# A change to a kernel

A Trainium2 kernel in raw Bass for eight cores. Each change is traced through the code before it is run; then its result is given, and at the end why.

## The inputs

The reference program's inputs, by name, type and shape, before any split over the cores:

~~~text
L0_attn_x: float32 [16, 1024, 256]
L0_attn_W_ret: float32 [256, 256]
L0_attn_b_ret: float32 [256]
L0_attn_ln1_scale: float32 [256]
L0_attn_ln1_bias: float32 [256]
L0_attn_W1: float32 [256, 1024]
L0_attn_b1: float32 [1024]
L0_attn_W2: float32 [1024, 256]
L0_attn_b2: float32 [256]
L0_attn_ln2_scale: float32 [256]
L0_attn_ln2_bias: float32 [256]
L0_ffn_W_fc: float32 [1024, 256]
L0_ffn_ln_w: float32 [1024]
L0_ffn_ln_b: float32 [1024]
L0_ffn_W_proj: float32 [256, 1024]
~~~

## The kernel

This version passes the check below. Parts that the changes do not touch are left out, as marked.

~~~python
from contextlib import ExitStack
import concourse.bass as bass
from concourse import mybir
F32 = mybir.dt.float32
F16 = mybir.dt.float16
U32 = mybir.dt.uint32
ALU = mybir.AluOpType
ACT = mybir.ActivationFunctionType
AX_X = mybir.AxisListType.X
P = 128
H = 256
F = 1024
KC = H // P
FC = F // P
TILES = 4
TOK = TILES * P
HALF = 512
NG = 4
LAG, LAG2 = 3, 3
EARLY, EARLY1 = 2, 1
SQ = 3
WARM_START, WARM_X0, WARM_PARTS, WARM_RET, WARM_SUMS, WARM_XHAT, WARM_LAST, WARM_X2 = 11, 9, 5, 7, 2, 2, 12, 3
NORM_SCALE = 2.0 ** 10
PART_SCALE = 2.0 ** 14
GATE_SCALE = 2.0 ** 6
EPS = 1e-5
# ... lines 27 to 30 left out
N_COLUMNS = _next
ROWS = ("s1", "bias1", "b2", "s2", "bias2")
S_RET, S_W1, S_W1_RAW, S_B1, S_BIAS1, S_W2, S_LNW, S_LNB = range(8)
S_GELU = S_W1_RAW
X0T_AT, GATES_AT, STAT1_AT, RET_AT, X2T_AT = 1, 3, 2, 5, 6
VARIANCE_AT, FINISH_AT, STATX_AT = 4, 7, 2
XHAT_AT, STATZ_AT = 2, 7
X0T0_AT, GATES0_AT, STATX0_AT = 3, 4, 3
X1_FIRST_AT, STAT1_FIRST_AT, STATX1_AT = 2, 3, 6
BIAS_FIRST = 2
BY_VECTOR = 3
LAG_LAST, X2_LAST_AT, UP_LAST_AT, LAG_END = 6, 1, 3, 4
def preln_retention_ffn_ternary_kernel(nc, x, W_ret, W1, W2, W_fcT, W_projT, columns, b_rows, out):
    B, S, _ = x.shape
    BLOCKS = B * S // TOK
    assert S == 2 * TOK and BLOCKS == 4
    LAST = BLOCKS - 1
    X1_BY_VECTOR = (0, LAST)
    x_flat = x.rearrange("b s d -> (b s) d")
    out_flat = out.rearrange("b s d -> (b s) d")
    with ExitStack() as ctx:
        def sb(name, shape, dt=F32):
            return ctx.enter_context(nc.sbuf_tensor(name, shape, dt))
        def sem(name):
            return ctx.enter_context(nc.semaphore(name))
# ... lines 56 to 63 left out
        bret_half, b1_full, gate_col = sb("bret_half", [P, KC]), sb("b1_full", [P, FC]), sb("gate_col", [P, FC])
        rows = sb("rows", [P, len(ROWS), H])
        cs_row, bp_row = sb("cs_row", [P, H]), sb("bp_row", [P, H])
        def column(name):
            return cols[:, slice(*COLUMNS[name])]
        s1_row, hbias_row, b2_row, s2_row, bias2_row = (rows[:, n] for n in range(len(ROWS)))
        ident, ones = sb("ident", [P, P]), sb("ones", [P, P])
# ... lines 71 to 81 left out
        ret_scale, w1_scale, w2_scale, gate_back, lnb_back = (
            sb(n, [P, 1]) for n in ("ret_scale", "w1_scale", "w2_scale", "gate_back", "lnb_back"))
        lnb_scaled, rest = sb("lnb_scaled", [P, FC]), sb("rest", [P, 2 * FC])
        x_in, x_bias = sb("x_in", [P, 2, TILES, H]), sb("x_bias", [P, 2, TILES, H])
        x0, hs, xhat = sb("x0", [P, TILES, H]), sb("hs", [P, TILES, H]), sb("xhat", [P, TILES, H])
        h_res = sb("h_res", [P, 2, TILES, H])
        z = sb("z", [P, TILES, H])
        x1, x2 = sb("x1", [P, 2, TILES, H]), sb("x2", [P, TILES, H])
        y = sb("y", [P, 2, TILES, H])
        g2 = sb("g2", [P, FC, TOK])
        square = sb("square", [P, SQ, TOK])
        g_sum = sb("g_sum", [P, 2, TOK])
        x0T_hi, x0T_lo = sb("x0T_hi", [P, KC, TOK], F16), sb("x0T_lo", [P, KC, TOK], F16)
        xhT_hi, xhT_lo = sb("xhT_hi", [P, KC, TOK], F16), sb("xhT_lo", [P, KC, TOK], F16)
        x2T_hi, x2T_lo = sb("x2T_hi", [P, KC, TOK], F16), sb("x2T_lo", [P, KC, TOK], F16)
        tanh, ret = sb("tanh", [P, KC, TOK]), sb("ret", [P, 2, KC, TOK])
        g1T_hi, g1T_lo = sb("g1T_hi", [P, FC, TOK], F16), sb("g1T_lo", [P, FC, TOK], F16)
        g2T_hi, g2T_lo = sb("g2T_hi", [P, FC, TOK], F16), sb("g2T_lo", [P, FC, TOK], F16)
        scratch = [g2[:, 4 * n:4 * n + 4].rearrange("p c n -> p (c n)") for n in range(2)]
        w2_raw = x1[:].rearrange("p s t n -> p (s t) n")
        w1_junk = y[:].rearrange("p s t n -> p s (t n)")
        w1_product = y[:].rearrange("p s t n -> p s (t n)")[:, 1]
        w2_junk = g2T_hi[:].rearrange("p c n -> p (c n)").bitcast(F32)
        parts = g2T_lo[:].rearrange("p c n -> p (c n)")[:, 0:FC * P].rearrange("p (c m) -> p c m", m=P)
        part_rows = square[:, 0, 0:H]
        pick_cs, pick_bp = square[:, 1, 0:P], square[:, 1, P:2 * P]
        LN = ("x", "h", "z", "1")
        bn = {n: sb(f"bn_{n}", [P, TILES, 6]) for n in LN}
# ... lines 110 to 115 left out
        acc = [ctx.enter_context(nc.psum_tensor(f"acc{j}", [P, 2, H], F32)) for j in range(2)]
        ring = [ctx.enter_context(nc.psum_tensor(f"ring{j}", [P, HALF], F32)) for j in range(NG)]
        front = [ctx.enter_context(nc.psum_tensor(f"front{j}", [P, HALF], F32)) for j in range(2)]
# ... lines 119 to 147 left out
        xhat_ready, hmul_done, hres_ready = sem("xhat_ready"), sem("hmul_done"), sem("hres_ready")
        xh_transposed, xh_hi, xh_lo = sem("xh_transposed"), sem("xh_hi"), sem("xh_lo")
        up1, gelu1, g1_hi, g1_lo = sem("up1"), sem("gelu1"), sem("g1_hi"), sem("g1_lo")
        down1, z_ready = sem("down1"), sem("z_ready")
        zn_done, zmul_done, z_shifted, x1_ready = (sem(n) for n in ("zn_done", "zmul_done", "z_shifted", "x1_ready"))
        x2_ready, x1b_ready, gback_ready = sem("x2_ready"), sem("x1b_ready"), sem("gback_ready")
        x2_transposed, x2_hi, x2_lo = sem("x2_transposed"), sem("x2_hi"), sem("x2_lo")
        up2, gelu2 = sem("up2"), sem("gelu2")
        g2_hi, g2_lo, squared = sem("g2_hi"), sem("g2_lo"), sem("squared")
        g_added, sq_added = sem("g_added"), sem("sq_added")
        g_totals, sq_totals, g_means, g_diff = (
            sem(n) for n in ("g_totals", "sq_totals", "g_means", "g_diff"))
        down2, centred, y_ready = sem("down2"), sem("centred"), sem("y_ready")
        moved = sem("moved")
        x0_first, x2_first = sem("x0_first"), sem("x2_first")
        block = ctx.enter_context(nc.Block())
        def nth(b, per, n):
            return b * per + n
        def x0t_at(k):
            return X0T0_AT if k == 0 else X0T_AT
        def gates_at(k):
            return GATES0_AT if k == 0 else GATES_AT
        def stat1_at(k):
            return STAT1_FIRST_AT if k == 1 else STAT1_AT
        def store_tiles(b):
            return 1 if b == LAST else 2
        def statx_at(k):
            return {0: STATX0_AT, 1: STATX1_AT}.get(k, STATX_AT)
        def early(k):
            return 0 if k == LAST else EARLY
        def runs(b):
            return 0 <= b < BLOCKS
        def loads_of(b):
            return 16 * (b // 2) if b % 2 == 0 else 16 * (b // 2 + 1)
        def add_chunk(engine, b, n, c, src, slots, done, added):
            engine.wait_ge(done, nth(b, FC, c + 1))
            if c > 1:
                engine.wait_ge(added, nth(b, FC - 1, c - 1))
            engine.tensor_tensor(g_sum[:, n], src[:, 0] if c == 1 else g_sum[:, n], src[:, c % slots], ALU.add)\
                .then_inc(added, 1)
        @block.sync
        def _(sp):
            def tokens(flat, b, first=0, tiles=TILES):
                return flat[b * TOK + first * P:b * TOK + (first + tiles) * P, :].rearrange("(t p) d -> p t d", p=P)
            def load(b):
                sp.dma_start(x_in[:, b % 2], tokens(x_flat, b)).then_inc(x_loaded[b % 2], 16)
            def weight(dst, src, name):
                sp.dma_start(dst, src.rearrange("(c p) d -> p c d", p=P)).then_inc(loaded[name], 16)
            for j in range(2):
                sp.dma_start(x_in[:, 0, 2 * j:2 * j + 2], tokens(x_flat, 0, 2 * j, 2)).then_inc(x_first[j], 16)
            weight(wret_raw[:], W_ret, "W_ret")
            weight(w1_raw[:], W1, "W1")
            load(1)
            weight(w2_raw, W2, "W2")
            weight(wfc_raw[:], W_fcT, "W_fc")
            sp.dma_start(rows[:].rearrange("p n d -> p (n d)"), b_rows.partition_broadcast(P))\
                .then_inc(loaded["rows"], 16)
            weight(wproj_raw[:], W_projT, "W_proj")
            for k in range(-1, BLOCKS + 2):
                if runs(k + 3) and runs(k + 1):
                    sp.wait_ge(xbias_ready, nth(k + 1, 1, 1))
                    load(k + 3)
                if runs(k - 2):
                    b = k - 2
                    step = store_tiles(b)
                    for t in range(0, TILES, step):
                        sp.wait_ge(y_ready, nth(b, TILES, t + step))
                        sp.dma_start(tokens(out_flat, b, t, step), y[:, b % 2, t:t + step])\
                            .then_inc(y_stored[b % 2], 16)
            for n, s in enumerate(y_stored):
                sp.wait_ge(s, sum(16 * TILES // store_tiles(b) for b in range(n, BLOCKS, 2)))
        @block.gpsimd
        def _(pool):
            pool.memset(warm[:], 1.0).then_inc(constants, 1)
            pool.memset(ones[:], 1.0).then_inc(constants, 1)
            pool.memset(ident[:], 0.0).then_inc(constants, 1)
            pool.wait_ge(constants, 3)
# ... lines 225 to 233 left out
            def inverse_root(n, b):
                pool.wait_ge(st_ready[n], nth(b, 1, 1))
                pool.tensor_tensor(rstd[n][:], var_eps[n][:], expo[:], ALU.pow).then_inc(rs_done[n], 1)
                pool.wait_ge(rs_done[n], nth(b, 1, 1))
            def normalise(dst, src, n, done, first=0):
                for t in range(first, TILES):
                    last = pool.tensor_scalar(dst[:, t], src[:, t], neg_mean[n][:, t:t + 1],
                                              rstd[n][:, t:t + 1], ALU.add, ALU.mult)
                last.then_inc(done, 1)
            def over_tiles(row):
                return row[:, None, :].to_broadcast([P, TILES, H])
            def w1_low(half):
                cut = slice(half * F // 2, (half + 1) * F // 2)
                pool.tensor_scalar(w1_product[:, cut], w1_raw[:, 1, cut], w1_inv[:, 1:2], None, ALU.mult)\
                    .then_inc(w1_product_done, 1)
                pool.wait_ge(w1_product_done, half + 1)
                pool.wait_ge(w1_hi_done, KC)
                pool.tensor_tensor(w1_lo[:, 1, cut], w1_product[:, cut], w1_hi[:, 1, cut], ALU.subtract)\
                    .then_inc(w1_lo_rest, 1)
            def gate_roots(b):
                inverse_root("g", b)
                pool.tensor_scalar(g_back[:], rstd["g"][:], gate_back[:, 0:1], None, ALU.mult)\
                    .then_inc(gback_ready, 1)
            def add_bias(b):
                pool.tensor_tensor(x_bias[:, b % 2], x_in[:, b % 2], over_tiles(bias2_row), ALU.add)\
                    .then_inc(xbias_ready, 1)
            def first_bias(b):
                pool.wait_ge(st_ready["x"], nth(b, 1, 1))
                add_bias(b)
            def residual(b):
                pool.wait_ge(xhat_ready, nth(b, 1, 1))
                pool.tensor_tensor(h_res[:, b % 2], xhat[:], over_tiles(s1_row), ALU.mult).then_inc(hmul_done, 1)
                pool.wait_ge(hmul_done, nth(b, 1, 1))
                pool.tensor_tensor(h_res[:, b % 2], h_res[:, b % 2], over_tiles(hbias_row), ALU.add)\
                    .then_inc(hres_ready, 1)
            def step(k):
                if runs(k - 1):
                    b = k - 1
                    if b != LAST:
                        inverse_root("1", b)
                        normalise(x2, x1[:, b % 2], "1", x2_ready)
# ... lines 275 to 291 left out
                    inverse_root("x", k + 2)
                    normalise(x0, x_in[:, k % 2], "x", x0_ready)
                if k == 0:
                    inverse_root("z", k)
                if runs(k + 1) and k > 1:
                    residual(k + 1)
                if k == LAST:
                    inverse_root("z", k)
                if runs(k - 1):
                    if k == BLOCKS:
                        pool.wait_ge(sq_totals, nth(k - 2, 1, 1))
                    for c in range(1, FC):
                        add_chunk(pool, k - 1, 1, c, square, SQ, squared, sq_added)
                        if k == LAST and c == FC // 2 - 1:
                            inverse_root("1", k)
                            normalise(x2, x1[:, k % 2], "1", x2_ready, BY_VECTOR)
                        if k == BLOCKS and c == 2:
                            gate_roots(k - 2)
                if runs(k) and k not in X1_BY_VECTOR:
                    inverse_root("z", k)
                    normalise(x1[:, k % 2], z, "z", zn_done)
                    pool.wait_ge(zn_done, k)
# ... lines 314 to 341 left out
        def _(act):
            act.dma_start(cols[:], columns).then_inc(loaded["cols"], 16)
            act.wait_ge(constants, 2)
            act.activation(warm_act[:], ones[:, 0:1], ACT.Gelu_apprx_tanh)
            def high_parts(b, dst, transposed, done):
                for m in range(KC):
                    act.wait_ge(transposed, nth(b, KC, m + 1))
                    act.activation(dst[:, m], front[m][:], ACT.Copy).then_inc(done, 1)
            def gates_tanh(b):
                for m in range(KC):
                    act.wait_ge(gates_ready, nth(b, KC, m + 1))
                    act.activation(tanh[:, m], front[m][:], ACT.Tanh, bias=bret_half[:, m:m + 1],
                                   scale=ret_scale[:, 0:1]).then_inc(tanh_ready, 1)
            def abs_sums(n):
                act.wait_ge(loaded[("W_fc", "W_proj")[n]], 16)
                act.activation(scratch[n], (wfc_raw, wproj_raw)[n][:].rearrange("p c d -> p (c d)"), ACT.Abs,
                               accum_out=abs_sum[:, n:n + 1]).then_inc(sums_abs, 1)
            def w2_high(half):
                cut = slice(half * FC // 2, (half + 1) * FC // 2)
                act.activation(w2_hi[:, cut], w2_raw[:, cut], ACT.Copy, scale=part_inv[:, S_W2:S_W2 + 1])\
                    .then_inc(w2_hi_done, 1)
            def gelu_second(b, c):
                act.wait_ge(up2, nth(b, FC, c + 1))
                if b == LAST:
                    act.wait_ge(g_added, nth(b - 1, FC - 1, max(c, 1)))
                    act.wait_ge(g2_lo, nth(b - 1, FC, c + 1))
                act.activation(g2[:, c], ring[c % NG][:], ACT.Gelu, scale=1.0 / NORM_SCALE).then_inc(gelu2, 1)
            def squares(b, c):
                if c >= SQ:
                    act.wait_ge(sq_added, nth(b, FC - 1, max(c - SQ, 1)))
                elif b == LAST:
                    act.wait_ge(sq_added, nth(b - 1, FC - 1, FC - 1))
                act.activation(square[:, c % SQ], g2[:, c], ACT.Square).then_inc(squared, 1)
            def product_out(b):
                act.wait_ge(y_stored[b % 2], 2 * 16 * (b // 2))
                act.wait_ge(down2, nth(b, 1, 1))
                for j in range(2):
                    act.activation(y[:, b % 2, 2 * j:2 * j + 2].rearrange("p t d -> p (t d)"),
                                   acc[j][:].rearrange("p t d -> p (t d)"), ACT.Copy).then_inc(moved, 1)
            def gelu_and_high(k, c):
                g = ring[c % NG]
                act.wait_ge(up1, nth(k, FC, c + 1))
                act.activation(g[:], g[:], ACT.Gelu_apprx_tanh, bias=b1_full[:, c:c + 1],
                               scale=w1_scale[:, 0:1]).then_inc(gelu1, 1)
                act.wait_ge(gelu1, nth(k, FC, c + 1))
                act.activation(g1T_hi[:, c], g[:], ACT.Copy, scale=part_inv[:, S_GELU:S_GELU + 1])\
                    .then_inc(g1_hi, 1)
            def step(k):
                for c in range(FC):
                    if runs(k):
                        gelu_and_high(k, c)
                    if k == 0 and c == 0:
                        w2_high(1)
                    if c == x0t_at(k) and runs(k + 1):
                        high_parts(k + 1, x0T_hi, x0_transposed, x0_hi)
                    if c == gates_at(k) and runs(k + 1):
                        gates_tanh(k + 1)
                    if c == X2T_AT and runs(k - 1) and k != BLOCKS:
                        high_parts(k - 1, x2T_hi, x2_transposed, x2_hi)
                b = k - 1
                if runs(b):
                    gelu_second(b, 0)
                for c in range(FC):
                    if runs(b):
                        if c + 1 < FC:
                            gelu_second(b, c + 1)
                        act.wait_ge(gelu2, nth(b, FC, c + 1))
                        act.activation(g2T_hi[:, c], g2[:, c], ACT.Copy, scale=gate_col[:, c:c + 1])\
                            .then_inc(g2_hi, 1)
                        for n in (() if (b, c) == (LAST, FC - 2) else (c - 1, c) if (b, c) == (LAST, FC - 1) else (c,)):
                            squares(b, n)
                    if k == BLOCKS and c == 0:
                        product_out(k - 2)
                    if k == LAST and c == FC - 3:
                        high_parts(k, x2T_hi, x2_transposed, x2_hi)
                    if c == (0 if k == 0 else XHAT_AT) and runs(k + 1):
                        high_parts(k + 1, xhT_hi, xh_transposed, xh_hi)
            act.wait_ge(loaded["W_ret"], 16)
            act.activation(square[:, 0], wret_raw[:].rearrange("p c n -> p (c n)"), ACT.Square,
                           accum_out=sq_sum[:, S_RET:S_RET + 1]).then_inc(sums_ret, 1)
            act.wait_ge(ret_scaled, 1)
            act.activation(wret_hi[:], wret_raw[:], ACT.Copy, scale=part_inv[:, S_RET:S_RET + 1])\
                .then_inc(wret_hi_done, 1)
            high_parts(0, x0T_hi, x0_transposed, x0_hi)
# ... lines 426 to 447 left out
        def _(dve):
            count = [0]
            def go(instruction):
                count[0] += 1
                instruction.then_inc(dve_setup, 1)
            def settle():
                dve.wait_ge(dve_setup, count[0])
            def link(instruction):
                go(instruction)
                settle()
            def small_columns():
# ... lines 459 to 465 left out
                link(dve.tensor_tensor(sq_sum[:, S_LNW:S_LNB + 1], small[:, 2:4], small[:, 2:4], ALU.mult))
            def power_roots(n, squares):
                link(dve.tensor_scalar(sq_all[:, n], squares, 2.0 ** -120, 4.0, ALU.max, ALU.mult))
                link(dve.tensor_scalar(root[:, n].bitcast(U32), sq_all[:, n].bitcast(U32), 1, 0x7F800000,
                                       ALU.logical_shift_right, ALU.bitwise_and))
                link(dve.reciprocal(ipow2[:, n], root[:, n]))
            def powers(n, done, value):
                dve.tensor_scalar(part_inv[:, n], ipow2[:, n], PART_SCALE * 2.0 ** -64, None, ALU.mult)\
                    .then_inc(done, 1)
                link(dve.tensor_scalar(pow2[:, n], root[:, n], 2.0 ** 64, None, ALU.mult))
                dve.wait_ge(done, value)
            def retention_scale():
                dve.wait_ge(totals_ret, 1)
                power_roots(slice(S_RET, S_RET + 1), ring[0][:, 0:1])
                powers(slice(S_RET, S_RET + 1), ret_scaled, 1)
                dve.tensor_scalar(ret_scale[:], pow2[:, S_RET:S_RET + 1], 0.5 / (NORM_SCALE * PART_SCALE), None,
                                  ALU.mult).then_inc(ret_scaled, 1)
            def retention_low():
                dve.wait_ge(wret_hi_done, 1)
                dve.scalar_tensor_tensor(wret_lo[:], wret_raw[:], part_inv[:, S_RET:S_RET + 1], wret_hi[:],
                                         ALU.mult, ALU.subtract).then_inc(wret_lo_done, 1)
            def w1_squares():
                dve.wait_ge(sums_w1, KC)
                link(dve.tensor_tensor(w1s_sq[:], w1_sq[:], s1_sq[:], ALU.mult))
                for n, src in ((S_W1, w1s_sq), (S_W1_RAW, w1_sq)):
                    dve.tensor_reduce(out=sq_sum[:, n:n + 1], in_=src[:], axis=AX_X, op=ALU.add)\
                        .then_inc(squares_w1, 1)
            def w1_root():
                dve.wait_ge(totals_w1, 1)
                power_roots(slice(S_W1, S_W1 + 1), ring[2][:, 0:1])
            def w1_scales():
                powers(slice(S_W1, S_W1 + 1), w1_scaled, 1)
                dve.tensor_scalar(w1_inv[:], column("s1"), part_inv[:, S_W1:S_W1 + 1], None, ALU.mult)\
                    .then_inc(w1_scaled, 1)
                link(dve.tensor_scalar(w1_scale[:], pow2[:, S_W1:S_W1 + 1], 1.0 / (NORM_SCALE * PART_SCALE), None,
                                       ALU.mult))
            def w1_low():
                dve.wait_ge(w1_hi_done, 1)
                dve.scalar_tensor_tensor(w1_lo[:, 0], w1_raw[:, 0], w1_inv[:, 0:1], w1_hi[:, 0],
                                         ALU.mult, ALU.subtract).then_inc(w1_lo_done, 1)
            def hidden_sums():
                go(dve.tensor_copy(sq_all[:, S_W1_RAW:S_BIAS1 + 1], ring[2][:, 1:4]))
                go(dve.tensor_copy(w1s_total[:], ring[2][:, 0:1]))
            def hidden_scales():
# ... lines 510 to 518 left out
                dve.wait_ge(b1_products, 1)
                dve.tensor_tensor(b1_full[:], b1_sums, column("b1"), ALU.add).then_inc(b1_ready, 1)
            def thresholds():
                dve.wait_ge(totals_abs, 1)
                dve.tensor_scalar(thr[:], abs_sums_all, 0.5 / (H * F), 0.5e-6, ALU.mult, ALU.add)\
                    .then_inc(abs_read, 1)
                dve.wait_ge(abs_read, 1)
                dve.tensor_scalar(nthr[:], thr[:], -1.0, None, ALU.mult).then_inc(nthr_ready, 1)
# ... lines 527 to 535 left out
            def w2_low(half):
                dve.wait_ge(w2_hi_done, half + 1)
                cut = slice(half * FC // 2, (half + 1) * FC // 2)
                dve.scalar_tensor_tensor(w2_lo[:, cut], w2_raw[:, cut], part_inv[:, S_W2:S_W2 + 1], w2_hi[:, cut],
                                         ALU.mult, ALU.subtract).then_inc(w2_lo_done, 1)
            def bias_rows():
                dve.wait_ge(loaded["rows"], 16)
                dve.tensor_scalar(s1_row, s1_row, 1.0 / NORM_SCALE, None, ALU.mult).then_inc(rows_ready, 1)
                dve.tensor_tensor(hbias_row, hbias_row, b2_row, ALU.add).then_inc(rows_ready, 1)
            def below():
                dve.wait_ge(sums_abs, 2)
                dve.tensor_scalar(scratch[1], wproj_raw[:].rearrange("p c d -> p (c d)"), nthr[:, 1:2], None,
                                  ALU.is_lt).then_inc(below_done[1], 1)
            def ternary(n, half):
                raw, dst = ((wfc_raw, qfc), (wproj_raw, qproj))[n]
                cut = slice(half * raw.shape[1] // 2, (half + 1) * raw.shape[1] // 2)
                flat, flat_dst = (t[:, cut].rearrange("p c d -> p (c d)") for t in (raw, dst))
                dve.wait_ge(below_done[n], 1)
                dve.scalar_tensor_tensor(flat_dst, flat, thr[:, n:n + 1], scratch[n][:, half * F:(half + 1) * F],
                                         ALU.is_gt, ALU.subtract).then_inc(ternary_done, 1)
# ... lines 556 to 570 left out
            def copy_parts():
                dve.wait_ge(part_sums, 1)
                dve.tensor_copy(part_rows, ring[2][:, 0:H]).then_inc(parts_copied, 1)
            def ternary_rows():
                dve.wait_ge(part_totals, 1)
                dve.tensor_copy(cs_row[:], ring[3][:, 0:H]).then_inc(ternary_rows_ready, 1)
                dve.tensor_scalar(bp_row[:], ring[3][:, H:2 * H], lnb_back[:, 0:1], None, ALU.mult)\
                    .then_inc(ternary_rows_ready, 1)
# ... lines 579 to 581 left out
            def aggregate(n, b, var_scale, eps):
                dve.wait_ge(bn_done[n], nth(b, 1, 1))
                for t in range(TILES):
                    last = dve.bn_aggr(mv[n][:, t], bn[n][:, t])
                last.then_inc(mv_done[n], 1)
                dve.wait_ge(mv_done[n], nth(b, 1, 1))
                dve.tensor_scalar(neg_mean[n][:], mv[n][:, :, 0], -1.0, None, ALU.mult)
                dve.tensor_scalar(var_eps[n][:], mv[n][:, :, 1], var_scale, eps, ALU.mult, ALU.add)\
                    .then_inc(st_ready[n], 1)
            def moments(n, src):
                for t in range(TILES):
                    last = dve.bn_stats(bn[n][:, t], src[:, t])
                last.then_inc(bn_done[n], 1)
            def statistics(n, b, src, var_scale, eps):
                moments(n, src)
                aggregate(n, b, var_scale, eps)
            def moments_x(b):
                dve.wait_ge(x_loaded[b % 2], loads_of(b))
                moments("x", x_in[:, b % 2])
            def aggregate_x(b):
                if b > 0:
                    dve.wait_ge(x0_ready, nth(b - 1, 1, 1))
                aggregate("x", b, NORM_SCALE ** -2, EPS * NORM_SCALE ** -2)
            def normalise(b, dst, src, n, done, tiles=TILES):
                dve.wait_ge(rs_done[n], nth(b, 1, 1))
                for t in range(tiles):
                    last = dve.tensor_scalar(dst[:, t], src[:, t], neg_mean[n][:, t:t + 1],
                                             rstd[n][:, t:t + 1], ALU.add, ALU.mult)
                last.then_inc(done, 1)
            def low_parts(b, dst_hi, dst_lo, hi_done, lo_done):
                for m in range(KC):
                    dve.wait_ge(hi_done, nth(b, KC, m + 1))
                    dve.tensor_tensor(dst_lo[:, m], front[m][:], dst_hi[:, m], ALU.subtract).then_inc(lo_done, 1)
            def scan(b, chunks=range(KC)):
                for m in chunks:
                    dve.wait_ge(tanh_ready, nth(b, KC, m + 1))
                    dve.tensor_tensor_scan(ret[:, b % 2, m], halves[:], tanh[:, m],
                                           -2.0 if b % 2 == 0 else ret[:, 0, m, TOK - 1:TOK],
                                           ALU.mult, ALU.add).then_inc(scan_ready, 1)
            def residual_in(b):
                for j in range(2):
                    dve.wait_ge(ret_back, nth(b, 2, j + 1))
                    dve.scalar_tensor_tensor(hs[:, 2 * j:2 * j + 2].rearrange("p t d -> p (t d)"),
                                             front[j][:], NORM_SCALE / 4,
                                             x0[:, 2 * j:2 * j + 2].rearrange("p t d -> p (t d)"),
                                             ALU.mult, ALU.add).then_inc(hs_ready, 1)
                dve.wait_ge(hs_ready, nth(b, 2, 2))
                statistics("h", b, hs, NORM_SCALE ** -2, EPS)
            def gate_means(b):
                dve.wait_ge(g_totals, nth(b, 1, 1))
                dve.tensor_scalar(neg_mean_g[:], front[0][:, 0:TILES], -1.0 / F, None, ALU.mult).then_inc(g_means, 1)
                dve.wait_ge(g_means, nth(b, 2, 1))
                dve.tensor_tensor(mean2[:], neg_mean_g[:], neg_mean_g[:], ALU.mult).then_inc(g_means, 1)
            def centre(b, first=0, tiles=TILES):
                if first == 0:
                    dve.wait_ge(g_means, nth(b, 2, 2))
                    if b >= 2:
                        dve.wait_ge(y_stored[b % 2], 2 * 16 * (b // 2))
                    dve.wait_ge(down2, nth(b, 1, 1))
                    if b == LAST - 1:
                        dve.wait_ge(moved, 2)
                for t in range(first, first + tiles):
                    last = dve.scalar_tensor_tensor(y[:, b % 2, t], cs_row[:], neg_mean_g[:, t:t + 1],
                                                    y[:, b % 2, t] if b == LAST - 1 else acc[t // 2][:, t % 2],
                                                    ALU.mult, ALU.add)
                if first + tiles == TILES:
                    last.then_inc(centred, 1)
            def finish(b):
                gate_means(b)
                centre(b)
            def variance_g(b):
                dve.wait_ge(sq_totals, nth(b, 1, 1))
                dve.wait_ge(g_means, nth(b, 2, 2))
                dve.scalar_tensor_tensor(mean_sq[:], front[1][:, 0:TILES], 1.0 / F, mean2[:], ALU.mult, ALU.subtract)\
                    .then_inc(g_diff, 1)
                dve.wait_ge(g_diff, nth(b, 1, 1))
                dve.tensor_scalar(var_eps["g"][:], mean_sq[:], EPS, EPS, ALU.add, ALU.max).then_inc(st_ready["g"], 1)
            def finish_out(b, j):
                dve.wait_ge(gback_ready, nth(b, 1, 1))
                dve.wait_ge(x1b_ready, nth(b, 1, 1))
                dve.wait_ge(centred, nth(b, 1, 1))
                for t in (2 * j, 2 * j + 1):
                    dve.scalar_tensor_tensor(y[:, b % 2, t], y[:, b % 2, t], g_back[:, t:t + 1],
                                             x1[:, b % 2, t], ALU.mult, ALU.add).then_inc(y_ready, 1)
            def add_gates(b, c):
                add_chunk(dve, b, 0, c, g2, FC, gelu2, g_added)
            def low_gates(b, c):
                dve.wait_ge(g2_hi, nth(b, FC, c + 1))
                dve.scalar_tensor_tensor(g2T_lo[:, c], g2[:, c], gate_col[:, c:c + 1],
                                         g2T_hi[:, c], ALU.mult, ALU.subtract).then_inc(g2_lo, 1)
            def first_out(k):
                dve.wait_ge(hres_ready, nth(k, 1, 1))
                for j in range(2):
                    dve.wait_ge(down1, nth(k, 2, j + 1))
                    dve.scalar_tensor_tensor(z[:, 2 * j:2 * j + 2], acc[j][:], w2_scale[:, 0:1],
                                             h_res[:, k % 2, 2 * j:2 * j + 2], ALU.mult, ALU.add)\
                        .then_inc(z_ready, 1)
            def statistics_z(k):
                dve.wait_ge(z_ready, nth(k, 2, 2))
                statistics("z", k, z, 1.0, EPS)
            def statistics_1(k):
                dve.wait_ge(x1_ready, nth(k, 1, 1))
                statistics("1", k, x1[:, k % 2], NORM_SCALE ** -2, EPS * NORM_SCALE ** -2)
            def first_normalised(k):
                x1_k = x1[:, k % 2]
                dve.wait_ge(st_ready["z"], nth(k, 1, 1))
                for t in range(TILES):
                    last = dve.scalar_tensor_tensor(x1_k[:, t], z[:, t], neg_mean["z"][:, t:t + 1], s2_row,
                                                    ALU.add, ALU.mult)
                last.then_inc(z_shifted, 1)
                dve.wait_ge(z_shifted, X1_BY_VECTOR.index(k) + 1)
                dve.wait_ge(rs_done["z"], nth(k, 1, 1))
                dve.wait_ge(xbias_ready, nth(k, 1, 1))
                for t in range(TILES):
                    last = dve.scalar_tensor_tensor(x1_k[:, t], x1_k[:, t], rstd["z"][:, t:t + 1],
                                                    x_bias[:, k % 2, t], ALU.mult, ALU.add)
                last.then_inc(x1_ready, 1)
            def last_stretch(k):
                b, x1_k = k - 1, x1[:, k % 2]
                statistics_z(k)
                low_gates(b, 0)
                first_normalised(k)
                statistics_1(k)
                low_gates(b, 1)
                add_gates(b, 1)
                normalise(k, x2, x1_k, "1", x2_first, BY_VECTOR)
                low_gates(b, 2)
                low_gates(b, 3)
                low_parts(k, x2T_hi, x2T_lo, x2_hi, x2_lo)
                for c in range(4, FC):
                    low_gates(b, c)
                    add_gates(b, c - 2)
            def last_block(b):
                add_gates(b - 1, 6)
                add_gates(b - 1, 7)
                low_gates(b, 0)
                gate_means(b - 1)
                centre(b - 1)
                variance_g(b - 1)
                for c in range(1, FC):
                    if c > 1:
                        add_gates(b, c - 1)
                    low_gates(b, c)
                    if c == 5:
                        finish_out(b - 1, 0)
                add_gates(b, FC - 1)
                finish_out(b - 1, 1)
                gate_means(b)
                centre(b, 0, 1)
                variance_g(b)
                centre(b, 1, TILES - 1)
                for j in range(2):
                    finish_out(b, j)
            def step(k):
                if runs(k - 2):
# ... lines 737 to 764 left out
                if k == 0:
                    low_parts(1, xhT_hi, xhT_lo, xh_hi, xh_lo)
                    copy_parts()
                first_out(k)
                if k == LAST:
                    last_stretch(k)
                else:
                    for c in range(FC):
                        if runs(k - 1):
                            if c > 0:
                                add_gates(k - 1, c)
                            low_gates(k - 1, c)
                        if c == XHAT_AT and runs(k + 1) and k > 0:
                            low_parts(k + 1, xhT_hi, xhT_lo, xh_hi, xh_lo)
                        if c == STATZ_AT:
                            statistics_z(k)
                if k == 0:
                    ternary_rows()
            small_columns()
            for j in range(2):
                dve.wait_ge(x_first[j], 16)
# ... lines 786 to 813 left out
        def _(pe):
            def keep_warm(n, bank=acc[0][:].rearrange("p t d -> p (t d)")):
                for j in range(n):
                    pe.matmul(bank, warm[:, 0:P], warm[:], start=True, stop=True)
            def transposes(src, done):
                for m in range(KC):
                    for t in range(TILES):
                        last = pe.transpose(front[m][:, t * P:(t + 1) * P], src[:, t, m * P:(m + 1) * P], ident[:])
                    last.then_inc(done, 1)
            def over_partitions(dst, src, done):
                pe.matmul(dst, ones[:], src, start=True, stop=True).then_inc(done, 1)
            def bias_products(c0, c1):
                for c in range(c0, c1):
                    for kc in range(KC):
                        last = pe.matmul(b1_sums[:, c:c + 1], w1_raw[:, kc, c * P:(c + 1) * P],
                                         column("bias1")[:, kc:kc + 1], start=(kc == 0), stop=(kc == KC - 1))
                if c1 == FC:
                    last.then_inc(b1_products, 1)
            def products(dst, parts, first=True, last=True, **kw):
                for n, (lhsT, rhs) in enumerate(parts):
                    mm = pe.matmul(dst, lhsT, rhs, start=first and n == 0, stop=last and n == len(parts) - 1, **kw)
                return mm
# ... lines 836 to 845 left out
            def retention_back(b):
                for m in range(KC):
                    pe.wait_ge(scan_ready, nth(b, KC, m + 1))
                    for t in range(TILES):
                        if m == 0 and t == TILES // 2:
                            pe.wait_ge(tanh_ready, nth(b, KC, KC))
                        mm = pe.transpose(front[t // 2][:, (t % 2) * H + m * P:(t % 2) * H + (m + 1) * P],
                                          ret[:, b % 2, m, t * P:(t + 1) * P], ident[:])
                        if m == KC - 1 and t % 2:
                            mm.then_inc(ret_back, 1)
            def up_first(k, c):
                cols_c = slice(c * P, (c + 1) * P)
                if k == 0 and c == FC // 2:
                    pe.wait_ge(w1_lo_rest, 2)
                for kc in range(KC):
                    if c == 0:
                        pe.wait_ge(xh_hi, nth(k, KC, kc + 1))
                        if k == 0:
                            pe.wait_ge((w1_lo_done, w1_lo_rest)[kc], 1)
                    products(ring[c % NG][:], ((w1_hi[:, kc, cols_c], xhT_hi[:, kc]),
                                               (w1_lo[:, kc, cols_c], xhT_hi[:, kc])), first=kc == 0, last=False)
                for kc in range(KC):
                    if c == 0:
                        pe.wait_ge(xh_lo, nth(k, KC, kc + 1))
                    mm = products(ring[c % NG][:], ((w1_hi[:, kc, cols_c], xhT_lo[:, kc]),),
                                  first=False, last=kc == KC - 1)
                mm.then_inc(up1, 1)
# ... lines 873 to 875 left out
                    toks = slice(t * P, (t + 1) * P)
                    mm = products(acc[t // 2][:, t % 2], ((g1T_hi[:, c, toks], w2_hi[:, c]),
                                                          (g1T_hi[:, c, toks], w2_lo[:, c]),
                                                          (g1T_lo[:, c, toks], w2_hi[:, c])),
                                  first=c == 0 and t % 2 == 0, last=c == FC - 1, skip_group_check=True)
                    if c == FC - 1 and t % 2:
                        mm.then_inc(down1, 1)
            def up_second(b, c):
                if c >= NG:
                    pe.wait_ge(gelu2, nth(b, FC, c - NG + 1))
                elif b == LAST:
                    pe.wait_ge(gelu2, nth(b - 1, FC, FC + c - NG + 1))
                if b == 0 and c == 0:
                    pe.wait_ge(ternary_done, 4)
                products(ring[c % NG][:], [
                    (qfc[:, kc, c * P:(c + 1) * P], part[:, kc])
                    for kc in range(KC) for part in (x2T_hi, x2T_lo)]).then_inc(up2, 1)
            def totals(b, n):
                pe.wait_ge((g_added, sq_added)[n], nth(b, FC - 1, FC - 1))
                for t in range(TILES):
                    last = pe.matmul(front[n][:, t:t + 1], g_sum[:, n, t * P:(t + 1) * P], ones[:, 0:1],
                                     start=True, stop=True)
                last.then_inc((g_totals, sq_totals)[n], 1)
            def down_second(b, c):
                pe.wait_ge(g2_lo, nth(b, FC, c + 1))
                for t in range(TILES):
                    toks = slice(t * P, (t + 1) * P)
                    mm = products(acc[t // 2][:, t % 2], ((g2T_hi[:, c, toks], qproj[:, c]),
                                                          (g2T_lo[:, c, toks], qproj[:, c])),
                                  first=c == 0 and t % 2 == 0, last=c == FC - 1, skip_group_check=True)
                if c == FC - 1:
                    mm.then_inc(down2, 1)
            def part_products():
                pe.wait_ge(parts_ready, 2)
                pe.wait_ge(ternary_done, 4)
                for c in range(FC):
                    last = pe.matmul(ring[2][:, 0:H], parts[:, c], qproj[:, c], start=(c == 0), stop=(c == FC - 1))
                last.then_inc(part_sums, 1)
            def part_rows_out():
                pe.wait_ge(parts_copied, 1)
                pe.matmul(ring[3][:, 0:H], pick_cs, part_rows, start=True, stop=True)
                pe.matmul(ring[3][:, H:2 * H], pick_bp, part_rows, start=True, stop=True)\
                    .then_inc(part_totals, 1)
            def starts_early(k):
                return k > 1
# ... lines 921 to 999 left out
            def last_block(b):
                for c in range(EARLY, FC + LAG_END):
                    if c == LAG_END - 1:
                        totals(b - 1, 0)
                    if c == LAG_END:
                        totals(b - 1, 1)
                        pe.wait_ge(moved, 2)
                    if c < FC:
                        up_second(b, c)
                    if c >= LAG_END:
                        down_second(b, c - LAG_END)
                pe.wait_ge(g_diff, nth(b - 1, 1, 1))
                for n in range(2):
                    totals(b, n)
# ... lines 1014 to 1046 left out
CORES = 8
AS_THEY_ARE = ("L0_attn_W_ret", "L0_attn_W1", "L0_attn_W2")
TRANSPOSED = ("L0_ffn_W_fc", "L0_ffn_W_proj")
AS_COLUMNS = ("L0_attn_b_ret", "L0_attn_ln1_scale", "L0_attn_ln1_bias", "L0_attn_b1", "L0_ffn_ln_w", "L0_ffn_ln_b")
AS_ROWS = ("L0_attn_ln1_scale", "L0_attn_ln1_bias", "L0_attn_b2", "L0_attn_ln2_scale", "L0_attn_ln2_bias")
def kernel(**inputs):
# ... lines 1053 to 1064 left out
    args = [nc.dram_tensor(name + "_dram", a.shape, F32, kind="ExternalInput").ap() for name, a in in_maps[0].items()]
    out = nc.dram_tensor("out_dram", in_maps[0]["x"].shape, F32, kind="ExternalOutput").ap()
# ... lines 1067 to 1071 left out
~~~

## The check

Each version is built for the chip and then run in the instruction-level simulator with its race detector on. The run must end, and the outputs must be finite and agree with the reference within bounds. A version can fail by a data race, a semaphore race, a deadlock, NaN or inf, wrong values, a read of memory that it has not written, or a refusal by the build. The simulator fills memory that was never written with NaN and refuses most reads of bytes that still belong to an earlier tile. The race detector takes semaphore waits and drains, with what follows from them, as order. Queue order serves between TensorE's matmuls and transposes, except in the row-tile case below; on another engine it does not order a compute instruction's write after an earlier compute instruction's read, whatever the distance. It also counts as data races, when nothing orders them, two engines on one PSUM bank and 32-partition quadrant, reads included; two matmuls from different row tiles of one tiling mode into one bank and quadrant; and two Pool instructions in which different Q7 cores both read or both write the same 16 partitions, the cores being counted from each operand's start partition. A wait on an engine's compute instruction covers its earlier compute instructions. Most reads of SBUF or PSUM bytes last written under another tensor's name are refused, padding included.

## Change 1, to the kernel above

~~~diff
--- before.py
+++ after.py
@@ -39,7 +39,8 @@
 X1_FIRST_AT, STAT1_FIRST_AT, STATX1_AT = 2, 3, 6
 BIAS_FIRST = 2
 BY_VECTOR = 3
-LAG_LAST, X2_LAST_AT, UP_LAST_AT, LAG_END = 6, 1, 3, 4
+LAG_LAST, X2_LAST_AT, UP_LAST_AT, LAG_END = 4, 1, 4, 3
+X2_HIGH_LAST_AT = 4
 def preln_retention_ffn_ternary_kernel(nc, x, W_ret, W1, W2, W_fcT, W_projT, columns, b_rows, out):
     B, S, _ = x.shape
     BLOCKS = B * S // TOK
@@ -88,16 +89,16 @@
         z = sb("z", [P, TILES, H])
         x1, x2 = sb("x1", [P, 2, TILES, H]), sb("x2", [P, TILES, H])
         y = sb("y", [P, 2, TILES, H])
-        g2 = sb("g2", [P, FC, TOK])
+        work = sb("work", [P, FC, TOK])
         square = sb("square", [P, SQ, TOK])
-        g_sum = sb("g_sum", [P, 2, TOK])
         x0T_hi, x0T_lo = sb("x0T_hi", [P, KC, TOK], F16), sb("x0T_lo", [P, KC, TOK], F16)
         xhT_hi, xhT_lo = sb("xhT_hi", [P, KC, TOK], F16), sb("xhT_lo", [P, KC, TOK], F16)
         x2T_hi, x2T_lo = sb("x2T_hi", [P, KC, TOK], F16), sb("x2T_lo", [P, KC, TOK], F16)
         tanh, ret = sb("tanh", [P, KC, TOK]), sb("ret", [P, 2, KC, TOK])
         g1T_hi, g1T_lo = sb("g1T_hi", [P, FC, TOK], F16), sb("g1T_lo", [P, FC, TOK], F16)
         g2T_hi, g2T_lo = sb("g2T_hi", [P, FC, TOK], F16), sb("g2T_lo", [P, FC, TOK], F16)
-        scratch = [g2[:, 4 * n:4 * n + 4].rearrange("p c n -> p (c n)") for n in range(2)]
+        scratch = [work[:, 4 * n:4 * n + 4].rearrange("p c n -> p (c n)") for n in range(2)]
+        g_sum = [work[:, 2 * n:2 * n + 2] for n in range(2)]
         w2_raw = x1[:].rearrange("p s t n -> p (s t) n")
         w1_junk = y[:].rearrange("p s t n -> p s (t n)")
         w1_product = y[:].rearrange("p s t n -> p s (t n)")[:, 1]
@@ -154,7 +155,7 @@
         x2_transposed, x2_hi, x2_lo = sem("x2_transposed"), sem("x2_hi"), sem("x2_lo")
         up2, gelu2 = sem("up2"), sem("gelu2")
         g2_hi, g2_lo, squared = sem("g2_hi"), sem("g2_lo"), sem("squared")
-        g_added, sq_added = sem("g_added"), sem("sq_added")
+        g_started, g_added, sq_added = sem("g_started"), sem("g_added"), sem("sq_added")
         g_totals, sq_totals, g_means, g_diff = (
             sem(n) for n in ("g_totals", "sq_totals", "g_means", "g_diff"))
         down2, centred, y_ready = sem("down2"), sem("centred"), sem("y_ready")
@@ -179,12 +180,6 @@
             return 0 <= b < BLOCKS
         def loads_of(b):
             return 16 * (b // 2) if b % 2 == 0 else 16 * (b // 2 + 1)
-        def add_chunk(engine, b, n, c, src, slots, done, added):
-            engine.wait_ge(done, nth(b, FC, c + 1))
-            if c > 1:
-                engine.wait_ge(added, nth(b, FC - 1, c - 1))
-            engine.tensor_tensor(g_sum[:, n], src[:, 0] if c == 1 else g_sum[:, n], src[:, c % slots], ALU.add)\
-                .then_inc(added, 1)
         @block.sync
         def _(sp):
             def tokens(flat, b, first=0, tiles=TILES):
@@ -257,6 +252,12 @@
             def add_bias(b):
                 pool.tensor_tensor(x_bias[:, b % 2], x_in[:, b % 2], over_tiles(bias2_row), ALU.add)\
                     .then_inc(xbias_ready, 1)
+            def add_square(b, c):
+                pool.wait_ge(squared, nth(b, FC, c + 1))
+                if c > 1:
+                    pool.wait_ge(sq_added, nth(b, FC - 1, c - 1))
+                total = g_sum[b % 2][:, 1]
+                pool.tensor_tensor(total, total, square[:, (c - 1) % SQ], ALU.add).then_inc(sq_added, 1)
             def first_bias(b):
                 pool.wait_ge(st_ready["x"], nth(b, 1, 1))
                 add_bias(b)
@@ -298,10 +299,8 @@
                 if k == LAST:
                     inverse_root("z", k)
                 if runs(k - 1):
-                    if k == BLOCKS:
-                        pool.wait_ge(sq_totals, nth(k - 2, 1, 1))
                     for c in range(1, FC):
-                        add_chunk(pool, k - 1, 1, c, square, SQ, squared, sq_added)
+                        add_square(k - 1, c)
                         if k == LAST and c == FC // 2 - 1:
                             inverse_root("1", k)
                             normalise(x2, x1[:, k % 2], "1", x2_ready, BY_VECTOR)
@@ -361,17 +360,24 @@
                 act.activation(w2_hi[:, cut], w2_raw[:, cut], ACT.Copy, scale=part_inv[:, S_W2:S_W2 + 1])\
                     .then_inc(w2_hi_done, 1)
             def gelu_second(b, c):
+                g = ring[c % NG]
                 act.wait_ge(up2, nth(b, FC, c + 1))
-                if b == LAST:
-                    act.wait_ge(g_added, nth(b - 1, FC - 1, max(c, 1)))
-                    act.wait_ge(g2_lo, nth(b - 1, FC, c + 1))
-                act.activation(g2[:, c], ring[c % NG][:], ACT.Gelu, scale=1.0 / NORM_SCALE).then_inc(gelu2, 1)
+                act.activation(g[:], g[:], ACT.Gelu, scale=1.0 / NORM_SCALE).then_inc(gelu2, 1)
             def squares(b, c):
-                if c >= SQ:
-                    act.wait_ge(sq_added, nth(b, FC - 1, max(c - SQ, 1)))
-                elif b == LAST:
+                dst = square[:, (c - 1) % SQ]
+                if c == 0:
+                    dst = g_sum[b % 2][:, 1]
+                    if b >= 2:
+                        act.wait_ge(sq_totals, nth(b - 2, 1, 1))
+                elif c > SQ:
+                    act.wait_ge(sq_added, nth(b, FC - 1, c - SQ))
+                elif b > 0:
                     act.wait_ge(sq_added, nth(b - 1, FC - 1, FC - 1))
-                act.activation(square[:, c % SQ], g2[:, c], ACT.Square).then_inc(squared, 1)
+                act.activation(dst, ring[c % NG][:], ACT.Square).then_inc(squared, 1)
+            def start_sum(b):
+                if b >= 2:
+                    act.wait_ge(g_totals, nth(b - 2, 1, 1))
+                act.activation(g_sum[b % 2][:, 0], ring[0][:], ACT.Copy).then_inc(g_started, 1)
             def product_out(b):
                 act.wait_ge(y_stored[b % 2], 2 * 16 * (b // 2))
                 act.wait_ge(down2, nth(b, 1, 1))
@@ -406,13 +412,15 @@
                         if c + 1 < FC:
                             gelu_second(b, c + 1)
                         act.wait_ge(gelu2, nth(b, FC, c + 1))
-                        act.activation(g2T_hi[:, c], g2[:, c], ACT.Copy, scale=gate_col[:, c:c + 1])\
+                        act.activation(g2T_hi[:, c], ring[c % NG][:], ACT.Copy, scale=gate_col[:, c:c + 1])\
                             .then_inc(g2_hi, 1)
                         for n in (() if (b, c) == (LAST, FC - 2) else (c - 1, c) if (b, c) == (LAST, FC - 1) else (c,)):
                             squares(b, n)
+                        if c == 0:
+                            start_sum(b)
                     if k == BLOCKS and c == 0:
                         product_out(k - 2)
-                    if k == LAST and c == FC - 3:
+                    if k == LAST and c == X2_HIGH_LAST_AT:
                         high_parts(k, x2T_hi, x2_transposed, x2_hi)
                     if c == (0 if k == 0 else XHAT_AT) and runs(k + 1):
                         high_parts(k + 1, xhT_hi, xh_transposed, xh_hi)
@@ -664,10 +672,16 @@
                     dve.scalar_tensor_tensor(y[:, b % 2, t], y[:, b % 2, t], g_back[:, t:t + 1],
                                              x1[:, b % 2, t], ALU.mult, ALU.add).then_inc(y_ready, 1)
             def add_gates(b, c):
-                add_chunk(dve, b, 0, c, g2, FC, gelu2, g_added)
+                dve.wait_ge(gelu2, nth(b, FC, c + 1))
+                if c == 1:
+                    dve.wait_ge(g_started, nth(b, 1, 1))
+                else:
+                    dve.wait_ge(g_added, nth(b, FC - 1, c - 1))
+                total = g_sum[b % 2][:, 0]
+                dve.tensor_tensor(total, ring[c % NG][:], total, ALU.add).then_inc(g_added, 1)
             def low_gates(b, c):
                 dve.wait_ge(g2_hi, nth(b, FC, c + 1))
-                dve.scalar_tensor_tensor(g2T_lo[:, c], g2[:, c], gate_col[:, c:c + 1],
+                dve.scalar_tensor_tensor(g2T_lo[:, c], ring[c % NG][:], gate_col[:, c:c + 1],
                                          g2T_hi[:, c], ALU.mult, ALU.subtract).then_inc(g2_lo, 1)
             def first_out(k):
                 dve.wait_ge(hres_ready, nth(k, 1, 1))
@@ -702,29 +716,26 @@
                 low_gates(b, 0)
                 first_normalised(k)
                 statistics_1(k)
+                add_gates(b, 1)
                 low_gates(b, 1)
-                add_gates(b, 1)
                 normalise(k, x2, x1_k, "1", x2_first, BY_VECTOR)
-                low_gates(b, 2)
-                low_gates(b, 3)
+                for c in (2, 3):
+                    add_gates(b, c)
+                    low_gates(b, c)
                 low_parts(k, x2T_hi, x2T_lo, x2_hi, x2_lo)
                 for c in range(4, FC):
+                    add_gates(b, c)
                     low_gates(b, c)
-                    add_gates(b, c - 2)
             def last_block(b):
-                add_gates(b - 1, 6)
-                add_gates(b - 1, 7)
                 low_gates(b, 0)
                 gate_means(b - 1)
                 centre(b - 1)
                 variance_g(b - 1)
                 for c in range(1, FC):
-                    if c > 1:
-                        add_gates(b, c - 1)
+                    add_gates(b, c)
                     low_gates(b, c)
                     if c == 5:
                         finish_out(b - 1, 0)
-                add_gates(b, FC - 1)
                 finish_out(b - 1, 1)
                 gate_means(b)
                 centre(b, 0, 1)
@@ -853,8 +864,17 @@
                                           ret[:, b % 2, m, t * P:(t + 1) * P], ident[:])
                         if m == KC - 1 and t % 2:
                             mm.then_inc(ret_back, 1)
+            def gates_read(b, c):
+                if c == 0:
+                    pe.wait_ge(g_started, nth(b, 1, 1))
+                else:
+                    pe.wait_ge(g_added, nth(b, FC - 1, c))
+                pe.wait_ge(squared, nth(b, FC, c + 1))
+                pe.wait_ge(g2_lo, nth(b, FC, c + 1))
             def up_first(k, c):
                 cols_c = slice(c * P, (c + 1) * P)
+                if c < NG and k > 1:
+                    gates_read(k - 2, c + NG)
                 if k == 0 and c == FC // 2:
                     pe.wait_ge(w1_lo_rest, 2)
                 for kc in range(KC):
@@ -882,9 +902,9 @@
                         mm.then_inc(down1, 1)
             def up_second(b, c):
                 if c >= NG:
-                    pe.wait_ge(gelu2, nth(b, FC, c - NG + 1))
+                    gates_read(b, c - NG)
                 elif b == LAST:
-                    pe.wait_ge(gelu2, nth(b - 1, FC, FC + c - NG + 1))
+                    gates_read(b - 1, c + NG)
                 if b == 0 and c == 0:
                     pe.wait_ge(ternary_done, 4)
                 products(ring[c % NG][:], [
@@ -893,7 +913,7 @@
             def totals(b, n):
                 pe.wait_ge((g_added, sq_added)[n], nth(b, FC - 1, FC - 1))
                 for t in range(TILES):
-                    last = pe.matmul(front[n][:, t:t + 1], g_sum[:, n, t * P:(t + 1) * P], ones[:, 0:1],
+                    last = pe.matmul(front[n][:, t:t + 1], g_sum[b % 2][:, n, t * P:(t + 1) * P], ones[:, 0:1],
                                      start=True, stop=True)
                 last.then_inc((g_totals, sq_totals)[n], 1)
             def down_second(b, c):
~~~

### Trace

1. The hunks, in order.
   - Constants: `LAG_LAST` 6 to 4, `UP_LAST_AT` 3 to 4, `LAG_END` 4 to 3; new `X2_HIGH_LAST_AT = 4`.
   - SBUF: `g2` becomes `work`, separate `g_sum` is removed, `scratch` views `work`, and `g_sum[n]` is `work[:, 2n:2n+2]`.
   - Semaphores: `g_started` is new.
   - `add_chunk` is removed. Pool gets `add_square`, and its wait on `sq_totals` at `k == BLOCKS` goes.
   - ACT: `gelu_second` works in place in `ring[c % NG]`; `squares` and the `g2T_hi` copy read that ring bank; `start_sum` copies ring[0]; `high_parts` for the last block moves from c=5 to c=4.
   - DVE: `add_gates` and `low_gates` read `ring[c % NG]`; orders change in `last_stretch` and `last_block`.
   - PE: `gates_read` gates ring reuse in `up_first` and `up_second`; `totals` reads `g_sum[b % 2]`.

2. Space and names. `g_sum` was 2*512*4 = 4096 bytes per partition and is dropped, while `work` has the size of `g2`, so SBUF use falls. Every view of these bytes carries the name `work`.

3. Does the setup use of `scratch` collide with the first sums? `ternary` on DVE reads `scratch`, and ACT later writes `work[:, 1]` in `squares(0, 0)` and `work[:, 0]` in `start_sum(0)`. PE executes `pe.wait_ge(ternary_done, 4)` before `up_second(0, 0)`, and ACT waits `up2 >= 1` before either write. That chain orders them; g_sum[1] for b=1 is later still.

4. Are the sums written before they are read? For b=0, c=1, Pool waits `squared >= 2`, which covers square 0 written by ACT into `g_sum[0][:, 1]`. DVE at c=1 waits `g_started >= 1`, which follows `start_sum`. Both totals are initialised.

5. Reuse of the sums two blocks later. For b=2, ACT waits `sq_totals >= 1` and `g_totals >= 1`; for b=3 it waits for 2 of each. `totals(b-2, n)` itself waits for all seven additions, so the old adds and PE reads precede the new write. The removed Pool wait protected a single buffer, and this alternation replaces it.

6. Square slots. c=1,2,3 use slots 0,1,2; c=4 uses slot 0 and waits `sq_added >= 7b+1`, the addition of chunk 1. c=7 uses slot 0 and waits for 7b+4, the addition of chunk 4. For b>0, chunks 1 to 3 wait for 7b, the whole previous block. The slots close.

7. Ring rewrites by PE. `up_second(b, 4)` calls `gates_read(b, 0)`: `g_started >= b+1`, `squared >= 8b+1`, `g2_lo >= 8b+1`. `up_second(b, 5)` waits for `g_added >= 7b+1`, `squared >= 8b+2`, `g2_lo >= 8b+2`. `up_second(b, 7)` waits for 7b+3, 8b+4, 8b+4. `up_first(2, 0)` waits for block 0, chunk 4: `g_added >= 4`, `squared >= 5`, `g2_lo >= 5`. All readers of a bank finish before its rewrite.

8. Do these waits make a cycle? ACT iteration c issues gelu c+1, which needs the reads of chunk c-3. Squares c-3 was issued in iteration c-3, and the waits in `add_gates` and `low_gates` for c-3 are themselves met by earlier ACT work and DVE's own earlier addition. In block 2's last stretch, DVE finishes chunks 0 to 3 before `low_parts`, enough for `up_second(2, 7)`. ACT reaches `high_parts` after gelu 5, and Pool's last normalise needs squares 3 from iteration 3. The PE placement of the transposes in `step` is left out, so that part cannot be settled.

9. The tail. In `last_block`, c=2 runs `totals(2, 0)` and `up_second(3, 2)`; c=3 runs `totals(2, 1)`, waits `moved >= 2`, then `up_second(3, 3)` and `down_second(3, 0)`. ACT reaches `product_out(2)` after gelus 0 and 1 of block 3, whose products are issued before this loop's start at `EARLY` = 2. The printed waits make no loop.

10. Operand legality. `dve.tensor_tensor(total, ring[c % NG][:], total, ALU.add)` has one PSUM input, and `low_gates` has one PSUM tensor beside SBUF operands. Pool touches only SBUF. ACT writes fp32 in place in PSUM. These forms fit the engines.

11. Concurrency on one ring bank. The reads have moved from SBUF `g2` into PSUM, where reader against reader matters. The Trainium skill's page on PSUM states that two engines reading one bank and quadrant together collide, ScalarE with VectorE included, and that a bank must be guarded by semaphores rather than by address.

12. Take b=0, c=0, at step 1. ACT issues, on ring[0]: gelu 0 (`gelu2` = 1), the `g2T_hi` copy (`g2_hi` = 1), then `act.activation(dst, ring[c % NG][:], ACT.Square)` and `act.activation(g_sum[b % 2][:, 0], ring[0][:], ACT.Copy)`. DVE's `low_gates(0, 0)` has `dve.wait_ge(g2_hi, nth(b, FC, c + 1))`, a wait for 1, then reads ring[0] over all 128 partitions. Does any ACT wait stand between the copy and those two reads? For b=0, c=0, `squares` takes the first branch with b<2, so none; `start_sum` has none for b<2. Does DVE wait for `squared` or `g_started` first? Not in `low_gates`, and step 1 of DVE calls `low_gates(0, 0)` without `add_gates` when c=0. So DVE's read is unordered with both ACT reads of the same bank.

13. Middle trip, b=0, c=2. DVE's `add_gates(0, 2)` waits `gelu2 >= 3` and `g_added >= 1`, then reads ring[2]. ACT issued gelu 2 in iteration 1 and in iteration 2 copies ring[2] to `g2T_hi[:, 2]`. That copy waits for `gelu2 >= 3` too, so the two readers are released by the same event. `low_gates(0, 2)` waits `g2_hi >= 3` and meets ACT's square of ring[2], which waits only for all of an earlier block when b>0, and for nothing here. Two pairs on this chunk are open.

14. Could a later wait close it? `gates_read` gathers all three signals, but it holds only PE, after the reads. ACT's gelu c+4 follows through `up2`, again after them. Chunk 7 of the last block has the same open pair: DVE waits `gelu2 >= 32` while ACT copies ring[3].

15. Weighing. The sums, slots and ring rewrites close by steps 4 to 7. The unordered ACT and DVE reads of one ring bank arise first at block 0, chunk 0, depend on no left-out line of the read helpers, and recur on later chunks. A deadlock from unseen PE placement is only possible and would come in the last blocks. The forecast is a data race of the PSUM bank kind.

Verdict before the run: it fails with a data race (chance of passing: 4 in 100).

### Result

The version failed with a data race.

~~~text
PsumBankConflict: PSUM bank conflict (core 0): DVE READ(ring0) and the earlier Activation READ(ring0) both use PSUM bank 2, partitions 0-31, and nothing orders them: the earlier instruction is Activation instruction #68 and engine DVE is only synchronized with Activation instructions through #66.
Prior Instruction I-482 : ACT Activation out=[dt.float32@work_set:[[4096, 128], [1, 512]]] in=[dt.float32@ring0_set:[[512, 128], [1, 512]], 0, 1, 0] func=ActivationFunctionType.Copy  update:S[g_started]++1
Current Instruction I-1111 : DVE TensorScalarPtr wait:S[g2_hi]>=1 out=[dt.float16@g2T_lo_set:[[4096, 128], [1, 512]]] in=[dt.float32@ring0_set:[[512, 128], [1, 512]], dt.float32@gate_col_set:[[8, 128], [1, 1]], dt.float16@g2T_hi_set:[[4096, 128], [1, 512]]] op0=AluOpType.mult reverse0=False op1=AluOpType.subtract reverse1=False apply_transpose=False is_tensor_scalar_addr=False is_scalar_tensor_tensor=True is_tensor_tensor_scan=False negate_second_output=False  update:S[g2_lo]++1
~~~

## Trying a fix

Step 12 found this fault: DVE I-1111 waits g2_hi >= 1 in low_gates(0, 0), while ACT #68 is start_sum's I-482 on ring0; DVE is synchronized only through #66. Step 13's pairs need the same cure: squared before both DVE reads, plus g_started for chunk 0.

~~~diff
--- before.py
+++ after.py
@@ -673,5 +673,5 @@
                                              x1[:, b % 2, t], ALU.mult, ALU.add).then_inc(y_ready, 1)
             def add_gates(b, c):
-                dve.wait_ge(gelu2, nth(b, FC, c + 1))
+                dve.wait_ge(squared, nth(b, FC, c + 1))
                 if c == 1:
                     dve.wait_ge(g_started, nth(b, 1, 1))
@@ -682,4 +682,7 @@
             def low_gates(b, c):
                 dve.wait_ge(g2_hi, nth(b, FC, c + 1))
+                dve.wait_ge(squared, nth(b, FC, c + 1))
+                if c == 0:
+                    dve.wait_ge(g_started, nth(b, 1, 1))
                 dve.scalar_tensor_tensor(g2T_lo[:, c], ring[c % NG][:], gate_col[:, c:c + 1],
                                          g2T_hi[:, c], ALU.mult, ALU.subtract).then_inc(g2_lo, 1)
~~~

Each square follows its chunk's gelu and high copy on ACT, and start_sum is the only later read, so DVE now follows every ACT access to the bank. PE already waits for both engines before reuse. The new waits add Pool's sq_added(c - 3) to DVE's chain; the printed order still has no cycle. The main risk is a deadlock at the unprinted transposes of the last block with LAG_LAST = 4, or another hidden race. Chance of passing: 75 in 100.

The patched version failed with a data race.

~~~text
RaceCondition: Single-core race (core 0)
WRITE(x2T_hi) without proper synchronization with prior op READ(x2T_hi) which is PE instruction #1101, but this WRITE is only synchronized with PE instructions through #1084.
Prior Instruction I-2881 :  PE Matmult wait:S[g2_lo]>=20 out=[dt.float32@ring3_set:[[512, 128], [1, 512]]] in=[dt.float16@x2T_hi_set:[[1024, 128], [1, 512]], dt.float16@qfc_set+896:[[2048, 128], [1, 128]]] start_tensor_calc=True stop_tensor_calc=False tile_size=(128, 128) tile_position=(0, 0) 
Current Instruction I-691 : ACT Activation wait:S[x2_transposed]>=7 out=[dt.float16@x2T_hi_set:[[1024, 128], [1, 512]]] in=[dt.float32@front0_set:[[512, 128], [1, 512]], 0, 1, 0] func=ActivationFunctionType.Copy  update:S[x2_hi]++1
~~~

### A second try, on top of the first

The first fault is gone and the first cause held; another fault that it hid now shows. Waiting g2_lo >= 20 means block 2, chunk 3, so PE #1101 starts up_second(2, 7), which reads x2T_hi for block 2. ACT I-691 is high_parts(3)'s first write to x2T_hi; x2_transposed >= 7 orders it only through PE #1084, so the transposes precede that product. X2_HIGH_LAST_AT = 4 places the write in ACT iteration 4, whose newest product wait is up2 >= 22, for chunk 5. The changed lag likely moved the unprinted transpose call ahead of the product. A repair must put the write after up_second(2, 7): up2 >= 24. Waiting in the ACT step needs no left-out placement; DVE's x2T_lo write follows x2_hi, so it is covered too.

~~~diff
--- before.py
+++ after.py
@@ -422,4 +422,5 @@
                         product_out(k - 2)
                     if k == LAST and c == X2_HIGH_LAST_AT:
+                        act.wait_ge(up2, nth(k - 1, FC, FC))
                         high_parts(k, x2T_hi, x2_transposed, x2_hi)
                     if c == (0 if k == 0 else XHAT_AT) and runs(k + 1):
~~~

At up2 = 24 every block 2 read of x2T_hi and x2T_lo is complete. The wait ends: up_second(2, 7) needs chunk 3's square, issued in ACT iteration 3, and DVE's chunk 3 reads, issued before low_parts. Neither needs x2_hi. Remaining risks are a deadlock through the unprinted PE order and a further race that this one hid in the last block. Chance of passing: 83 in 100.

The patched version passed the check.

The run confirms that both reported races are gone and that the patched order does not deadlock in the simulator; it was not run on a chip. The patch cures both faults. The kept `g2_hi` wait is redundant beside `squared`. It gives up the overlap of ACT's and DVE's reads of one chunk, and ACT's gelu of chunk 6 now follows the last product of block 2. Where the transposes stand was a guess, but the ACT wait does not rest on it. No run tested the `add_gates` hunk alone.

## Why change 1 failed

The first fault is decided by the check and the Trainium skill's PSUM page: ScalarE and VectorE reads of one bank and quadrant collide. In the passing kernel ACT's high copy and squares and DVE's `low_gates` and `add_gates` read `g2` in SBUF, where a ScalarE read beside a VectorE read is harmless; `start_sum`'s read is new. The page reports status 1004 and mostly wrong data from colliding readers, so a chip would be harmed when they overlap; not run.

The second fault is a write after a read across engines: ACT may overwrite `x2T_hi` only after a wait that covers PE's last product from it. The wait for transposes covers only the PE instructions before them. In the passing kernel `high_parts` stood at `FC - 3`, after a gelu that waits only for chunk 6's product. The transpose wait must therefore have covered chunk 7's product, so the transposes likely stood after it.

The trace in hindsight. The forecast was right, for the true cause of the first message. Step 12 decided it.

Step 13 is false in "Two pairs on this chunk are open". There are three: `add_gates` against the `g2T_hi` copy, `add_gates` against the square, and `low_gates` against the square.

The trace missed the second fault. Step 8 has "ACT reaches `high_parts` after gelu 5" and asks only whether the waits make a cycle, not whether `up_second(2, 7)` may still be reading `x2T_hi`. Step 8 left the placement of the transposes open, and step 9 rested on left-out lines for where `up_second(3, 0)` and `up_second(3, 1)` are issued. The patched version passes, so neither placement deadlocks it in the simulator.

To carry over. When a buffer read by both ScalarE and VectorE moves from SBUF into PSUM, check that any two accesses by different engines to one bank and quadrant, reads included, are ordered one way or the other; a wait for the write of the data does not order two reads of it. When a lag or a place in a loop changes, check again that each overwrite of a shared buffer waits for the last read of its old contents.
